# A change to a kernel

A Trainium2 kernel in raw Bass. Each change is traced through the code before it is run; then its result is given, and at the end why.

## The inputs

From the reference program:

~~~python
kernel_name = 'mk_adj_resnorm_d2_adj_r2_2b12ed'
_drawn_inputs = setup_inputs
def setup_inputs(seed: int=0):
    np.random.seed(seed)
    _w = jnp.asarray
    def _rec_inputs():
        import jax
        import jax.numpy as jnp
        _gk = jax.random.key(seed)
        x = -0.000929 + 1 * jax.random.normal(jax.random.fold_in(_gk, 1), (2048, 128), jnp.float32)
        _w = (1.0 + jnp.arange(2048, dtype=jnp.float32)) ** (-0.5)
        _w = _w / _w.mean()
        _pij = jnp.clip(0.000976562 * _w[:, None] * _w[None, :], 0.0, 1.0)
        _a = jax.random.uniform(jax.random.fold_in(_gk, 2), (2048, 2048)) < _pij
        _a = jnp.logical_or(_a, jnp.eye(2048, dtype=bool))
        _af = _a.astype(jnp.float32)
        _af = _af * jax.random.uniform(jax.random.fold_in(_gk, 3), (2048, 2048), jnp.float32, 0.05, 1)
        adj = _af
        return (x, adj)
    x, adj = _rec_inputs()
    def _L0_gnn_setup():
        import jax, jax.numpy as jnp
        import numpy as np
        N = 4096
        D = 128
        key = jax.random.key(seed)
        kx, ka, kw1, kw2 = jax.random.split(key, 4)
        x = jax.random.normal(kx, (N, D), dtype=jnp.float32)
        A = jax.random.uniform(ka, (N, N), dtype=jnp.float32)
        s = 0.05
        W1 = jax.random.normal(kw1, (D, D), dtype=jnp.float32) * s
        b1 = jnp.zeros((D,), dtype=jnp.float32)
        W2 = jax.random.normal(kw2, (D, D), dtype=jnp.float32) * s
        b2 = jnp.zeros((D,), dtype=jnp.float32)
        return {'x': x, 'A': A, 'W1': W1, 'b1': b1, 'W2': W2, 'b2': b2}
    _L0_gnn_all = _L0_gnn_setup()
    _L0_gnn_in = {k: v for k, v in _L0_gnn_all.items() if k in ('W1', 'b1', 'W2', 'b2')}
    del _L0_gnn_all
    def _L1_gnn_setup():
        import jax, jax.numpy as jnp
        import numpy as np
        N = 4096
        F_IN = 128
        FILTERS = 128
        EDGE_PROB = 0.004
        key = jax.random.key(seed)
        k_x, k_a, k_w1, k_w2, k_w3 = jax.random.split(key, 5)
        x = jax.random.normal(k_x, (N, F_IN), dtype=jnp.float32)
        A = (jax.random.uniform(k_a, (N, N)) < EDGE_PROB).astype(jnp.float32)
        scale = 1.0 / np.sqrt(F_IN)
        W1 = jax.random.normal(k_w1, (F_IN, FILTERS), dtype=jnp.float32) * scale
        W2 = jax.random.normal(k_w2, (F_IN, FILTERS), dtype=jnp.float32) * scale
        W3 = jax.random.normal(k_w3, (F_IN, FILTERS), dtype=jnp.float32) * scale
        return {'x': x, 'A': A, 'W1': W1, 'W2': W2, 'W3': W3}
    _L1_gnn_all = _L1_gnn_setup()
    _L1_gnn_in = {k: v for k, v in _L1_gnn_all.items() if k in ('W1', 'W2', 'W3')}
    del _L1_gnn_all
    return {'x': x, 'adj': adj, 'L0_gnn_W1': _L0_gnn_in['W1'], 'L0_gnn_b1': _L0_gnn_in['b1'], 'L0_gnn_W2': _L0_gnn_in['W2'], 'L0_gnn_b2': _L0_gnn_in['b2'], 'L1_gnn_W1': _L1_gnn_in['W1'], 'L1_gnn_W2': _L1_gnn_in['W2'], 'L1_gnn_W3': _L1_gnn_in['W3']}
def setup_inputs(seed=0):
    import zlib
    import numpy as np
    out = dict(_drawn_inputs(seed))
    spreads = {'L0_gnn_b1': (0.0, 0.1), 'L0_gnn_b2': (0.0, 0.1)}
    factors = {}
    for name, (base, spread) in spreads.items():
        noise = np.random.default_rng([zlib.crc32(name.encode()), seed]).standard_normal(out[name].shape)
        drawn = base * np.exp(spread * noise) if base else spread * noise
        out[name] = jnp.asarray(drawn.astype(out[name].dtype))
    for name, factor in factors.items():
        out[name] = (out[name] * factor).astype(out[name].dtype)
    return out
~~~

## The kernel

This version passes the check below.

~~~python
from contextlib import ExitStack
import concourse.bass as bass
from concourse import mybir
P = 128
N = 2048
D = 128
TILES = N // P
CHUNK = 512
CHUNKS = N // CHUNK
TPC = CHUNK // P
GROUPS = 4
STREAMED = TILES // GROUPS - 1
BLOCKS = GROUPS * STREAMED
RING = 4
HOPS = 5
NORMED = (1, 4)
WEIGHTED = (0, 2, 3, 4)
TURNED = (1, 2, 3)
POST_AT = 2
ACT_STEPS = {
    0: {2: ["evacuate"], 6: ["operand"]},
    1: {4: ["evacuate"], 10: ["operand"]},
    2: {4: ["evacuate"], 6: ["operand"]},
    3: {4: ["evacuate"], 6: ["operand"]},
    4: {4: ["evacuate"]},
}
DVE_STEPS = {
    0: {6: ["operand"]},
    1: {5: ["residual"], 6: ["stats", "moments"], 8: ["apply"], 10: ["operand"]},
    2: {6: ["operand"], 7: ["products"]},
    3: {6: ["operand"], 7: ["products"]},
    4: {6: ["products", "stats"], 7: ["moments"], 9: ["apply"]},
}
NORM_STEPS = 4
HALVES = 2
EPS = 1e-5
assert BLOCKS % RING == 0 and TPC == GROUPS == CHUNKS
F32 = mybir.dt.float32
F32R = mybir.dt.float32r
ALU = mybir.AluOpType
ACT = mybir.ActivationFunctionType
W1, W2, B1, B2 = 0, D, 2 * D, 2 * D + 1
V1 = B2 + 1
V2, V3, PARAMS = V1 + D, V1 + 2 * D, V1 + 3 * D
def graph_layers(nc: bass.Bass, a_t, x_t, x_rows, params, out_rows):
    with ExitStack() as ctx:
        def sb(name, shape, dt=F32):
            return ctx.enter_context(nc.sbuf_tensor(name, shape, dt))
        def psum(name, shape, dt=F32):
            return ctx.enter_context(nc.psum_tensor(name, shape, dt))
        def sem(name):
            return ctx.enter_context(nc.semaphore(name))
        adj = sb("adj", [P, CHUNKS, BLOCKS, CHUNK])
        resident_high = sb("resident_high", [P, CHUNKS, GROUPS, CHUNK], F32R)
        resident_low = sb("resident_low", [P, CHUNKS, GROUPS, CHUNK], F32R)
        ring_high = sb("ring_high", [P, RING, CHUNK], F32R)
        ring_low = sb("ring_low", [P, RING, CHUNK], F32R)
        operand_high = sb("operand_high", [P, 2, TILES, D], F32R)
        operand_low = sb("operand_low", [P, 2, TILES, D], F32R)
        nodes = sb("nodes", [P, TILES, D])
        par = sb("par", [P, PARAMS])
        ident = sb("ident", [P, P])
        chunk_t = sb("chunk_t", [P, CHUNK])
        stats = sb("stats", [P, TPC, 6])
        moments = sb("moments", [P, TPC, 2])
        variance = sb("variance", [P, TPC])
        exponent = sb("exponent", [P, TPC])
        rstd = sb("rstd", [P, TPC])
        xt = nodes[:].rearrange("p t d -> p (t d)")
        staged = nodes[:].rearrange("p (j t) d -> p j (t d)", j=GROUPS)
        sums = psum("sums", [P, CHUNKS, CHUNK])
        turned = psum("turned", [P, TPC, D])
        weighted = psum("weighted", [P, TPC, D])
        first_banks = [sums[:, 1, :], sums[:, 2, :], sums[:, 3, :], turned[:].rearrange("p t d -> p (t d)")]
        adj_in = [sem(f"adj_in{n}") for n in range(BLOCKS)]
        staged_in = [sem(f"staged_in{j}") for j in range(GROUPS)]
        x_t_in = [sem(f"x_t_in{g}") for g in range(CHUNKS)]
        weights_in = sem("weights_in")
        x_in = sem("x_in")
        layer_0_in = sem("layer_0_in")
        layer_1_in = sem("layer_1_in")
        ident_zero = sem("ident_zero")
        ident_ready = sem("ident_ready")
        high_ready = sem("high_ready")
        low_ready = sem("low_ready")
        block_used = sem("block_used")
        resident_high_ready = sem("resident_high_ready")
        resident_low_ready = sem("resident_low_ready")
        first_multiplied = sem("first_multiplied")
        chunk_summed = sem("chunk_summed")
        chunk_evacuated = sem("chunk_evacuated")
        post_multiplied = sem("post_multiplied")
        operand_high_ready = sem("operand_high_ready")
        taken_over = sem("taken_over")
        residual_added = sem("residual_added")
        norm_step = sem("norm_step")
        exponent_ready = sem("exponent_ready")
        rstd_ready = sem("rstd_ready")
        out_stored = sem("out_stored")
        block = ctx.enter_context(nc.Block())
        half_tiles = TPC // HALVES
        last_hop_groups = [slice(c * TPC, (c + 1) * TPC) for c in range(CHUNKS - 1)]
        last_hop_groups += [slice(t, t + half_tiles) for t in range(TILES - TPC, TILES, half_tiles)]
        last_banks = [weighted, turned]
        whole_groups = len(NORMED) * CHUNKS - 1
        def measured(n):
            if isinstance(n, int) and n > whole_groups:
                return measured(n - 1) + NORM_STEPS - 1
            return n * NORM_STEPS + 3
        def applied(n):
            return n * NORM_STEPS + NORM_STEPS if n < whole_groups else measured(whole_groups + HALVES - 1) + n - whole_groups + 1
        @block.sync
        def _(sp):
            def load_streamed(c, n):
                k = n // STREAMED * (STREAMED + 1) + n % STREAMED
                sp.dma_start(adj[:, c, n, :], a_t[c, :, k, :]).then_inc(adj_in[n], 16)
            def load_staged(c, j):
                sp.dma_start(staged[:, j, :], a_t[c, :, j * (STREAMED + 1) + STREAMED, :]).then_inc(staged_in[j], 16)
            sp.dma_start(par[:, W1:W1 + D], params[:, W1:W1 + D]).then_inc(weights_in, 16)
            for g in range(CHUNKS):
                part = slice(g * CHUNK, (g + 1) * CHUNK)
                sp.dma_start(xt[:, part], x_t[:, part]).then_inc(x_t_in[g], 16)
            for n in range(BLOCKS):
                load_streamed(0, n)
                if n % STREAMED == STREAMED - 1:
                    sp.wait_ge(first_multiplied, n // STREAMED + 1)
                    load_staged(0, n // STREAMED)
            sp.dma_start(par[:, W2:V1], params[:, W2:V1]).then_inc(layer_0_in, 16)
            for c in range(1, CHUNKS):
                for n in range(BLOCKS):
                    sp.wait_ge(adj_in[n], 16 * c)
                    load_streamed(c, n)
                    if n % STREAMED == STREAMED - 1:
                        sp.wait_ge(resident_low_ready, (c - 1) * GROUPS + n // STREAMED + 1)
                        load_staged(c, n // STREAMED)
            sp.dma_start(par[:, V1:], params[:, V1:]).then_inc(layer_1_in, 16)
            sp.wait_ge(resident_low_ready, CHUNKS * GROUPS)
            sp.dma_start(nodes[:], x_rows).then_inc(x_in, 16)
            for n, tiles in enumerate(last_hop_groups):
                sp.wait_ge(norm_step, applied(CHUNKS + n))
                sp.dma_start(out_rows[:, tiles, :], nodes[:, tiles, :]).then_inc(out_stored, 16)
            sp.wait_ge(out_stored, 16 * len(last_hop_groups))
        @block.gpsimd
        def _(pool):
            nc.gpsimd.memset(ident[:], 0.0).then_inc(ident_zero, 1)
            pool.wait_ge(ident_zero, 1)
            nc.gpsimd.affine_select(out=ident[:], in_=ident[:], compare_op=ALU.not_equal, fill=1.0, base=0,
                                    pattern=[[-1, P]], channel_multiplier=1).then_inc(ident_ready, 1)
            nc.gpsimd.memset(exponent[:], -0.5).then_inc(exponent_ready, 1)
            pool.wait_ge(exponent_ready, 1)
            with pool.Fori(0, whole_groups) as n:
                pool.wait_ge(norm_step, measured(n))
                nc.gpsimd.tensor_tensor(rstd[:], variance[:], exponent[:], ALU.pow).then_inc(rstd_ready, 1)
            for half in range(HALVES):
                part = slice(half * half_tiles, (half + 1) * half_tiles)
                pool.wait_ge(norm_step, measured(whole_groups + half))
                nc.gpsimd.tensor_tensor(rstd[:, part], variance[:, part], exponent[:, part], ALU.pow
                                        ).then_inc(rstd_ready, 1)
        @block.tensor
        def _(pe):
            def post(hop, c):
                g = hop * CHUNKS + c
                pe.wait_ge(chunk_evacuated, g + 1)
                if hop == 2:
                    pe.wait_ge(layer_1_in, 16)
                pe.wait_ge(taken_over, CHUNKS + g)
                for t in range(TPC):
                    tile = chunk_t[:, t * P:(t + 1) * P]
                    if hop in TURNED:
                        last = nc.tensor.transpose(turned[:, t, :], tile, ident[:])
                    if hop in WEIGHTED:
                        w = {0: W2, 2: V1, 3: V2, 4: V3}[hop]
                        last = nc.tensor.matmul(weighted[:, t, :], tile, par[:, w:w + D], start=True, stop=True)
                last.then_inc(post_multiplied, 1)
            def first_product(g):
                pe.wait_ge(x_t_in[g], 16)
                for t in range(TPC):
                    k = g * TPC + t
                    last = nc.tensor.matmul(first_banks[g][:, t * D:(t + 1) * D], xt[:, k * P:(k + 1) * P],
                                            par[:, W1:W1 + D], start=True, stop=True)
                last.then_inc(first_multiplied, 1)
            def chunk(hop, c, before):
                g = hop * CHUNKS + c
                for k in range(TILES):
                    j, i = k // (STREAMED + 1), k % (STREAMED + 1)
                    if isinstance(c, int) and i == 0:
                        pe.wait_ge(taken_over, hop * CHUNKS + j + 1)
                    if k == POST_AT and before:
                        post(*before)
                    y_high, y_low = operand_high[:, hop % 2, k, :], operand_low[:, hop % 2, k, :]
                    out = sums[:, c, :]
                    if i < STREAMED:
                        n = j * STREAMED + i
                        a_high, a_low = ring_high[:, n % RING, :], ring_low[:, n % RING, :]
                        pe.wait_ge(high_ready, g * BLOCKS + n + 1)
                    else:
                        a_high, a_low = resident_high[:, c, j, :], resident_low[:, c, j, :]
                        if hop == 0:
                            pe.wait_ge(resident_high_ready, c * GROUPS + j + 1)
                    nc.tensor.matmul(out, y_high, a_high, start=(k == 0), stop=False)
                    nc.tensor.matmul(out, y_low, a_high, start=False, stop=False)
                    if i < STREAMED:
                        pe.wait_ge(low_ready, g * BLOCKS + n + 1)
                    elif hop == 0:
                        pe.wait_ge(resident_low_ready, c * GROUPS + j + 1)
                    last = nc.tensor.matmul(out, y_high, a_low, start=False, stop=(k == TILES - 1))
                    if i < STREAMED:
                        last.then_inc(block_used, 1)
                last.then_inc(chunk_summed, 1)
            pe.wait_ge(weights_in, 16)
            for g in range(CHUNKS):
                first_product(g)
            pe.wait_ge(ident_ready, 1)
            for hop in range(HOPS):
                chunk(hop, 0, (hop - 1, CHUNKS - 1) if hop else None)
                with pe.Fori(1, CHUNKS) as c:
                    chunk(hop, c, (hop, c - 1))
            pe.wait_ge(taken_over, HOPS * CHUNKS + CHUNKS - 1)
            for half in range(HALVES):
                pe.wait_ge(chunk_evacuated, HOPS * CHUNKS + half)
                for t in range(half_tiles):
                    k = half * half_tiles + t
                    last = nc.tensor.matmul(last_banks[half][:, t, :], chunk_t[:, k * P:(k + 1) * P],
                                            par[:, V3:V3 + D], start=True, stop=True)
                last.then_inc(post_multiplied, 1)
        @block.scalar
        def _(act):
            def evacuate(hop, c):
                if hop == 0:
                    act.wait_ge(layer_0_in, 16)
                act.wait_ge(chunk_summed, hop * CHUNKS + c + 1)
                if hop <= 1:
                    b = (B1, B2)[hop]
                    nc.scalar.activation(chunk_t[:], sums[:, c, :], ACT.Relu, bias=par[:, b:b + 1]
                                         ).then_inc(chunk_evacuated, 1)
                else:
                    nc.scalar.activation(chunk_t[:], sums[:, c, :], ACT.Copy).then_inc(chunk_evacuated, 1)
            def post_step(n, hop, c):
                for step in ACT_STEPS[hop].get(n, ()):
                    if step == "evacuate":
                        evacuate(hop, c)
                    else:
                        operand_tiles(hop, c)
            def operand_tiles(hop, c):
                if hop == 1:
                    act.wait_ge(norm_step, (c + 1) * NORM_STEPS)
                    source = nodes[:, bass.ts(c, TPC), :]
                else:
                    act.wait_ge(post_multiplied, hop * CHUNKS + c + 1)
                    source = weighted[:] if hop == 0 else turned[:]
                nc.scalar.activation(operand_high[:, (hop + 1) % 2, bass.ts(c, TPC), :], source, ACT.Copy
                                     ).then_inc(operand_high_ready, 1)
            def first_tiles(g):
                act.wait_ge(first_multiplied, g + 1)
                nc.scalar.activation(operand_high[:, 0, g * TPC:(g + 1) * TPC, :], first_banks[g], ACT.Copy
                                     ).then_inc(operand_high_ready, 1)
            def chunk(hop, c, before):
                g = hop * CHUNKS + c
                for n in range(BLOCKS):
                    if before:
                        post_step(n, *before)
                    j, i = n // STREAMED, n % STREAMED
                    if hop == 0:
                        if i == 0 and not before:
                            first_tiles(j)
                        act.wait_ge(adj_in[n], 16 * c + 16)
                    if before or n >= RING:
                        act.wait_ge(block_used, g * BLOCKS + n - RING + 1)
                    nc.scalar.activation(ring_high[:, n % RING, :], adj[:, c, n, :], ACT.Copy).then_inc(high_ready, 1)
                    if hop == 0 and i == STREAMED - 1:
                        act.wait_ge(staged_in[j], 16 * c + 16)
                        nc.scalar.activation(resident_high[:, c, j, :], staged[:, j, :], ACT.Copy
                                             ).then_inc(resident_high_ready, 1)
            for hop in range(HOPS):
                chunk(hop, 0, (hop - 1, CHUNKS - 1) if hop else None)
                with act.Fori(1, CHUNKS) as c:
                    chunk(hop, c, (hop, c - 1))
            act.wait_ge(chunk_summed, HOPS * CHUNKS)
            for half in range(HALVES):
                part = slice(half * half_tiles * P, (half + 1) * half_tiles * P)
                nc.scalar.activation(chunk_t[:, part], sums[:, CHUNKS - 1, part], ACT.Copy).then_inc(chunk_evacuated, 1)
        @block.vector
        def _(dve):
            def residual(c):
                group = nodes[:, c * TPC:(c + 1) * TPC, :]
                dve.wait_ge(x_in, 16)
                dve.wait_ge(post_multiplied, CHUNKS + c + 1)
                nc.vector.tensor_tensor(group, turned[:], group, ALU.add).then_inc(residual_added, 1)
            def add_products(hop, c):
                group = nodes[:, bass.ts(c, TPC), :]
                dve.wait_ge(post_multiplied, hop * CHUNKS + c + 1)
                nc.vector.scalar_tensor_tensor(group, weighted[:], 1.0 / 3.0, group, ALU.mult, ALU.add
                                               ).then_inc(taken_over, 1)
            def norm_stats(tiles):
                for t, tile in enumerate(tiles):
                    last = nc.vector.bn_stats(stats[:, t, :], nodes[:, tile, :])
                last.then_inc(norm_step, 1)
            def norm_moments(n, tiles, at=0):
                dve.wait_ge(norm_step, measured(n) - 2)
                for t in range(len(tiles)):
                    last = nc.vector.bn_aggr(moments[:, at + t, :], stats[:, t, :])
                last.then_inc(norm_step, 1)
                dve.wait_ge(norm_step, measured(n) - 1)
                nc.vector.tensor_scalar(variance[:, at:at + len(tiles)], moments[:, at:at + len(tiles), 1], EPS, None,
                                        ALU.add).then_inc(norm_step, 1)
            def norm_apply(n, tiles, at=0):
                dve.wait_ge(rstd_ready, n + 1)
                for t, tile in enumerate(tiles):
                    t += at
                    last = nc.vector.tensor_scalar(nodes[:, tile, :], nodes[:, tile, :], moments[:, t, 0:1],
                                                   rstd[:, t:t + 1], ALU.subtract, ALU.mult)
                last.then_inc(norm_step, 1)
            def operand_tiles(hop, c):
                dve.wait_ge(operand_high_ready, (hop + 1) * CHUNKS + c + 1)
                high, low = (o[:, (hop + 1) % 2, bass.ts(c, TPC), :] for o in (operand_high, operand_low))
                source = {0: weighted[:], 1: nodes[:, bass.ts(c, TPC), :]}.get(hop, turned[:])
                split = nc.vector.tensor_tensor(low, source, high.bitcast(F32), ALU.subtract)
                if hop < 2:
                    split.then_inc(taken_over, 1)
            def post_step(n, hop, c):
                for step in DVE_STEPS[hop].get(n, ()):
                    if step == "residual":
                        residual(c)
                    elif step == "operand":
                        operand_tiles(hop, c)
                    elif step == "products":
                        add_products(hop, c)
                    elif step == "stats":
                        if hop == 1:
                            dve.wait_ge(residual_added, c + 1)
                        else:
                            dve.wait_ge(taken_over, (hop + 1) * CHUNKS + c + 1)
                        norm_stats(range(c * TPC, (c + 1) * TPC))
                    else:
                        n = c if hop == 1 else CHUNKS + c
                        {"moments": norm_moments, "apply": norm_apply}[step](n, range(c * TPC, (c + 1) * TPC))
            def first_tiles(g):
                dve.wait_ge(operand_high_ready, g + 1)
                high, low = (o[:, 0, g * TPC:(g + 1) * TPC, :] for o in (operand_high, operand_low))
                nc.vector.tensor_tensor(low, first_banks[g], high.bitcast(F32), ALU.subtract).then_inc(taken_over, 1)
            def chunk(hop, c, before):
                g = hop * CHUNKS + c
                for n in range(BLOCKS):
                    if before:
                        post_step(n, *before)
                    j, i = n // STREAMED, n % STREAMED
                    if hop == 0 and i == 0 and not before:
                        first_tiles(j)
                    dve.wait_ge(high_ready, g * BLOCKS + n + 1)
                    nc.vector.tensor_tensor(ring_low[:, n % RING, :], adj[:, c, n, :],
                                            ring_high[:, n % RING, :].bitcast(F32), ALU.subtract).then_inc(low_ready, 1)
                    if hop == 0 and i == STREAMED - 1:
                        dve.wait_ge(resident_high_ready, c * GROUPS + j + 1)
                        nc.vector.tensor_tensor(resident_low[:, c, j, :], staged[:, j, :],
                                                resident_high[:, c, j, :].bitcast(F32), ALU.subtract
                                                ).then_inc(resident_low_ready, 1)
            for hop in range(HOPS):
                chunk(hop, 0, (hop - 1, CHUNKS - 1) if hop else None)
                if hop in NORMED:
                    for c in range(1, CHUNKS):
                        chunk(hop, c, (hop, c - 1))
                else:
                    with dve.Fori(1, CHUNKS) as c:
                        chunk(hop, c, (hop, c - 1))
            groups = [range(t.start, t.stop) for t in last_hop_groups[-HALVES:]]
            for half, tiles in enumerate(groups):
                added = nodes[:, tiles.start:tiles.stop, :]
                dve.wait_ge(post_multiplied, HOPS * CHUNKS + half)
                nc.vector.scalar_tensor_tensor(added, last_banks[half][:, 0:half_tiles, :], 1.0 / 3.0, added,
                                               ALU.mult, ALU.add).then_inc(taken_over, 1)
                dve.wait_ge(taken_over, (HOPS + 1) * CHUNKS + half)
                norm_stats(tiles)
                norm_moments(whole_groups + half, tiles, half * half_tiles)
            for half, tiles in enumerate(groups):
                norm_apply(whole_groups + half, tiles, half * half_tiles)
def kernel(x, adj, L0_gnn_W1, L0_gnn_b1, L0_gnn_W2, L0_gnn_b2, L1_gnn_W1, L1_gnn_W2, L1_gnn_W3):
    import numpy as np
    import concourse.bacc as bacc
    from concourse.bass_utils import run_bass_kernel_spmd
    x, adj = np.asarray(x), np.asarray(adj)
    arrays = {
        "a_t": adj.reshape(CHUNKS, CHUNK, TILES, P).transpose(0, 3, 2, 1),
        "x_t": x.T,
        "x_rows": x.reshape(TILES, P, D).transpose(1, 0, 2),
        "params": np.concatenate([np.asarray(L0_gnn_W1), np.asarray(L0_gnn_W2),
                                  np.asarray(L0_gnn_b1)[:, None], np.asarray(L0_gnn_b2)[:, None],
                                  np.asarray(L1_gnn_W1), np.asarray(L1_gnn_W2), np.asarray(L1_gnn_W3)], axis=1),
    }
    arrays = {name: np.ascontiguousarray(a) for name, a in arrays.items()}
    nc = bacc.Bacc("TRN2", target_bir_lowering=False, num_devices=1, dynamic_dma_scratch_size=1024)
    ins = [nc.dram_tensor(name, a.shape, F32, kind="ExternalInput").ap() for name, a in arrays.items()]
    out_rows = nc.dram_tensor("out_rows", (P, TILES, D), F32, kind="ExternalOutput").ap()
    graph_layers(nc, *ins, out_rows)
    r = run_bass_kernel_spmd(nc, [arrays], core_ids=[0])
    return np.asarray(r.results[0]["out_rows"]).transpose(1, 0, 2).reshape(N, D)
~~~

## The check

Each version is built for the chip and then run in the instruction-level simulator with its race detector on. The run must end, and the outputs must be finite and agree with the reference within bounds. A version can fail by a data race, a semaphore race, a deadlock, NaN or inf, wrong values, a read of memory that it has not written, or a refusal by the build. The simulator fills memory that was never written with NaN and refuses most reads of bytes that still belong to an earlier tile.

## Change 1, to the kernel above

~~~diff
--- before.py
+++ after.py
@@ -19,14 +19,14 @@
 POST_AT = 2
 ACT_STEPS = {
     0: {2: ["evacuate"], 6: ["operand"]},
-    1: {4: ["evacuate"], 10: ["operand"]},
+    1: {4: ["evacuate"], 11: ["operand"]},
     2: {4: ["evacuate"], 6: ["operand"]},
     3: {4: ["evacuate"], 6: ["operand"]},
     4: {4: ["evacuate"]},
 }
 DVE_STEPS = {
     0: {6: ["operand"]},
-    1: {5: ["residual"], 6: ["stats", "moments"], 8: ["apply"], 10: ["operand"]},
+    1: {5: ["residual"], 6: ["stats"], 7: ["moments"], 9: ["apply"], 11: ["operand"]},
     2: {6: ["operand"], 7: ["products"]},
     3: {6: ["operand"], 7: ["products"]},
     4: {6: ["products", "stats"], 7: ["moments"], 9: ["apply"]},
@@ -83,7 +83,8 @@
         ident_ready = sem("ident_ready")
         high_ready = sem("high_ready")
         low_ready = sem("low_ready")
-        block_used = sem("block_used")
+        high_used = sem("high_used")
+        low_used = sem("low_used")
         resident_high_ready = sem("resident_high_ready")
         resident_low_ready = sem("resident_low_ready")
         first_multiplied = sem("first_multiplied")
@@ -179,6 +180,21 @@
                     last = nc.tensor.matmul(first_banks[g][:, t * D:(t + 1) * D], xt[:, k * P:(k + 1) * P],
                                             par[:, W1:W1 + D], start=True, stop=True)
                 last.then_inc(first_multiplied, 1)
+            def low_product(hop, c, k):
+                j, i = k // (STREAMED + 1), k % (STREAMED + 1)
+                if i < STREAMED:
+                    n = j * STREAMED + i
+                    a_low = ring_low[:, n % RING, :]
+                    pe.wait_ge(low_ready, (hop * CHUNKS + c) * BLOCKS + n + 1)
+                else:
+                    a_low = resident_low[:, c, j, :]
+                    if hop == 0:
+                        pe.wait_ge(resident_low_ready, c * GROUPS + j + 1)
+                used = nc.tensor.matmul(sums[:, c, :], operand_high[:, hop % 2, k, :], a_low,
+                                        start=False, stop=(k == TILES - 1))
+                if i < STREAMED:
+                    used.then_inc(low_used, 1)
+                return used
             def chunk(hop, c, before):
                 g = hop * CHUNKS + c
                 for k in range(TILES):
@@ -188,24 +204,21 @@
                     if k == POST_AT and before:
                         post(*before)
                     y_high, y_low = operand_high[:, hop % 2, k, :], operand_low[:, hop % 2, k, :]
-                    out = sums[:, c, :]
                     if i < STREAMED:
                         n = j * STREAMED + i
-                        a_high, a_low = ring_high[:, n % RING, :], ring_low[:, n % RING, :]
+                        a_high = ring_high[:, n % RING, :]
                         pe.wait_ge(high_ready, g * BLOCKS + n + 1)
                     else:
-                        a_high, a_low = resident_high[:, c, j, :], resident_low[:, c, j, :]
+                        a_high = resident_high[:, c, j, :]
                         if hop == 0:
                             pe.wait_ge(resident_high_ready, c * GROUPS + j + 1)
-                    nc.tensor.matmul(out, y_high, a_high, start=(k == 0), stop=False)
-                    nc.tensor.matmul(out, y_low, a_high, start=False, stop=False)
+                    nc.tensor.matmul(sums[:, c, :], y_high, a_high, start=(k == 0), stop=False)
+                    used = nc.tensor.matmul(sums[:, c, :], y_low, a_high, start=False, stop=False)
                     if i < STREAMED:
-                        pe.wait_ge(low_ready, g * BLOCKS + n + 1)
-                    elif hop == 0:
-                        pe.wait_ge(resident_low_ready, c * GROUPS + j + 1)
-                    last = nc.tensor.matmul(out, y_high, a_low, start=False, stop=(k == TILES - 1))
-                    if i < STREAMED:
-                        last.then_inc(block_used, 1)
+                        used.then_inc(high_used, 1)
+                    if k >= 1:
+                        low_product(hop, c, k - 1)
+                last = low_product(hop, c, TILES - 1)
                 last.then_inc(chunk_summed, 1)
             pe.wait_ge(weights_in, 16)
             for g in range(CHUNKS):
@@ -265,7 +278,7 @@
                             first_tiles(j)
                         act.wait_ge(adj_in[n], 16 * c + 16)
                     if before or n >= RING:
-                        act.wait_ge(block_used, g * BLOCKS + n - RING + 1)
+                        act.wait_ge(high_used, g * BLOCKS + n - RING + 1)
                     nc.scalar.activation(ring_high[:, n % RING, :], adj[:, c, n, :], ACT.Copy).then_inc(high_ready, 1)
                     if hop == 0 and i == STREAMED - 1:
                         act.wait_ge(staged_in[j], 16 * c + 16)
@@ -346,6 +359,8 @@
                     j, i = n // STREAMED, n % STREAMED
                     if hop == 0 and i == 0 and not before:
                         first_tiles(j)
+                    if before or n >= RING:
+                        dve.wait_ge(low_used, g * BLOCKS + n - RING + 1)
                     dve.wait_ge(high_ready, g * BLOCKS + n + 1)
                     nc.vector.tensor_tensor(ring_low[:, n % RING, :], adj[:, c, n, :],
                                             ring_high[:, n % RING, :].bitcast(F32), ALU.subtract).then_inc(low_ready, 1)
~~~

### Trace

1. The diff, in order.
- `ACT_STEPS[1]` moves "operand" from block 10 to 11. `DVE_STEPS[1]` moves "moments" to 7, "apply" to 9 and "operand" to 11. These touch `nodes`, `stats`, `moments`, `rstd`, the operand buffers, `norm_step` and `taken_over`.
- `block_used` is replaced by `high_used` and `low_used`.
- New `low_product(hop, c, k)` issues the third matmul of a tile, with the waits on `low_ready` and `resident_low_ready`, and increments `low_used`.
- In the PE `chunk`, the second matmul increments `high_used`. The low product of tile k-1 follows the high products of tile k, and the last one follows the loop.
- ACT's reuse wait for `ring_high` becomes `high_used`.
- DVE gains a wait on `low_used` before writing `ring_low`.

2. PE order by hand, hop 0, c=0. k=0: wait `taken_over`>=1, wait `high_ready`>=1, two matmuls on `ring_high[0]`, `high_used`=1. k=1: two matmuls on slot 1, `high_used`=2, then low(0): wait `low_ready`>=1, `low_used`=1. k=2: `high_used`=3, then low(1). k=3 is resident (j=0, i=3): wait `resident_high_ready`>=1, two matmuls, then low(2). k=4: wait `taken_over`>=2, block 3, then low(3) on `resident_low`. k=15 is resident; low(14) covers block 11, and low(15) carries `stop=True` and then `chunk_summed`. Each chunk adds 12 to both counters, which matches `g * BLOCKS`.

3. Accumulation: is the first matmul of a chunk still the only one with start? `start=(k == 0)` is on the high product of k=0, and low(0) comes after it on the same engine. The Trainium skill says matmuls start and complete in program order and PSUM writes land in issue order. The `post` between tiles writes `turned` and `weighted`, which are other banks. The group is sound. The instruction that receives `chunk_summed` is a resident product, so it has only that one increment.

4. `ring_low` reuse. DVE writes block n into slot n%4 after `dve.wait_ge(low_used, g * BLOCKS + n - RING + 1)`. For n=4, g=0 that is 1, so low(0), the only reader of `ring_low[0]`, is complete. Middle case: n=0 of g=1 waits 12-4+1=9, which is block 8 of g=0, slot 0. Last case: n=11 of g=19 waits 228+11-3=236, which is block 7 of that chunk, slot 3. Right in each case.

5. `ring_high` reuse. Who reads a slot? PE does, with two matmuls, and so does DVE: `nc.vector.tensor_tensor(ring_low[:, n % RING, :], adj[:, c, n, :], ring_high[:, n % RING, :].bitcast(F32), ALU.subtract)`. ACT rewrites the slot after `act.wait_ge(high_used, g * BLOCKS + n - RING + 1)`. That increment is on the `y_low, a_high` matmul, before which PE has waited only for `high_ready` of that block. Nothing there has waited for that block's `low_ready`.

In the earlier code `block_used` sat on the matmul behind `pe.wait_ge(low_ready, g * BLOCKS + n + 1)`, so it also vouched for DVE's read. That cover left with the removed increment.

6. Does some other wait order DVE's read of block 0 against ACT's write of block 4 in hop 0, c=0? ACT's waits up to then are `first_multiplied`>=1, `adj_in[0..2]`, `staged_in[0]`>=16, `first_multiplied`>=2, `adj_in[3]`, `adj_in[4]` and `high_used`>=1.
- `first_multiplied` comes from PE's first products, which wait on loads only.
- `staged_in[0]` comes from SP's load, sent after `first_multiplied`>=1.
- `high_used`=1 comes from k=0, where PE has seen `taken_over`>=1. DVE's `first_tiles(0)` made that increment before it issued the block 0 subtract.

None of these follows the subtract. DVE may still be waiting or reading `ring_high[0]` when ACT writes block 4 there.

7. Does it hold in the steady state? For block n, `high_used` of n-4 follows low products only up to two tiles earlier, so what PE has learned of DVE stops before block n-4. Example: hop 2, c=1, n=8. ACT waits for the high product of block 4 (k=5), and PE has by then issued low(3), a resident tile. The last `low_ready` seen is block 2's, so DVE's read of block 4 is uncovered. The operand steps wait on `post_multiplied` or `norm_step`, which is no proof for every block either. The gap is in nearly every trip; on a late DVE the subtract would use the next block's high part.

8. Deadlock from the moved steps? Tightest place: hop 2, c=0, where PE at k=12 waits `taken_over`>=12, supplied by DVE's hop 1 operand step at n=11. By then PE has issued high and low through k=10, block 8. DVE blocks 9 and 10 need `low_used` through block 6; ACT blocks 9 and 10 need `high_used` through block 6. ACT's n=11 operand step needs `norm_step` from "apply" at DVE n=9, which needs Pool's `rstd`. Both steps precede block 11 on their queues. It proceeds.

9. "stats" at 6, "moments" at 7 and "apply" at 9 keep `norm_step` in the order 1, 2, 3, 4, and the `measured(n)` waits are unchanged. The post of hop 1 at the next chunk's k=2 waits `taken_over` `CHUNKS + g`, met by n=11 of the previous trip. Each new semaphore has PE as its only incrementer, so no wait can be met by another source.

10. Weighing: the one fault is `ring_high`. ACT's overwrite of a slot is ordered after PE's reads but not after DVE's read of the same slot, first at block 4 of hop 0. The missing order is certain; wrong values would depend on timing and come after it. The forecast is that the race detector reports a data race between ACT's write and DVE's read.

Verdict before the run: it fails with a data race (chance of passing: 4 in 100).

### Result

The version failed with a data race.

~~~text
RaceCondition: Single-core race (core 0)
WRITE(ring_high) without proper synchronization with prior op READ(ring_high) which is DVE instruction #2, but this WRITE is only synchronized with DVE instructions through #1.
Prior Instruction I-2417 : DVE TensorTensor wait:S[high_ready]>=1 out=[dt.float32r@ring_low_set:[[2048, 128], [1, 512]]] in=[dt.float32@adj_set:[[24576, 128], [1, 512]], dt.float32@ring_high_set:[[2048, 128], [1, 512]]] op=AluOpType.subtract  update:S[low_ready]++1
Current Instruction I-1474 : ACT Activation wait:S[high_used]>=1 out=[dt.float32r@ring_high_set:[[2048, 128], [1, 512]]] in=[dt.float32@adj_set+2048:[[24576, 128], [1, 512]], 0, 1, 0] func=ActivationFunctionType.Copy  update:S[high_ready]++1
~~~

## Trying a fix

Steps 5 and 6 found this. ACT I-1474, reading `adj_set+2048` (block 4), has only `high_used`>=1; DVE #2, I-2417, is the block 0 subtract, and #1 is `first_tiles(0)`. ACT must also wait for that subtract's `low_ready`, so high products stay ahead of low ones.

~~~diff
--- before.py
+++ after.py
@@ -280,4 +280,5 @@
                     if before or n >= RING:
                         act.wait_ge(high_used, g * BLOCKS + n - RING + 1)
+                        act.wait_ge(low_ready, g * BLOCKS + n - RING + 1)
                     nc.scalar.activation(ring_high[:, n % RING, :], adj[:, c, n, :], ACT.Copy).then_inc(high_ready, 1)
                     if hop == 0 and i == STREAMED - 1:
~~~

Block 4 waits for `low_ready`>=1, and block 0 of the next chunk for 9, block 8 of the chunk before: each is the slot's last subtract. A cycle is the new risk, but ACT's operand step at 11 needs DVE only through "apply" at 9, and ACT block 10 needs subtract 6, which precedes it. DVE alone increments `low_ready`, in order. A hidden fault elsewhere is the small remainder; a pass is expected. Chance of passing: 94 in 100.

The patched version passed the check.

The run confirms the repair in the simulator; the patched version was not run on a chip. The wait cures the fault and adds no more order than the shared slot needs: PE's `high_used` answers for the matmuls, DVE's `low_ready` for the subtract. The change keeps its split semaphores, its delayed low products and its moved steps. It gives up only ACT's unsafe head start over DVE in `ring_high`. No other place needs the same wait.

## Why change 1 failed

The rule that decides the case is that a rewriter of a buffer must be ordered after every read of the bytes it overwrites, on whichever engine the read runs. It follows from the race message and from the Trainium skill's architecture page: engines run independently, and unsynced access to the same memory is a real hazard. Before the change, PE's wait on `low_ready` ahead of the `block_used` increment gave that order. A chip could be harmed too, if DVE lags; that was not run.

The trace in hindsight. Steps 5 and 6 decided it: they name DVE as the second reader of `ring_high`, the lost cover of `block_used`, and block 4 of hop 0 as the first overwrite.

Step 9 is false in one case: "met by n=11 of the previous trip". For c=0 of hop 1 the post waits `taken_over`>=8, and the eighth increment is hop 0's last operand step, at n=6 of that trip; for c=1 to 3 (9, 10, 11) n=11 is right. Step 7's "what PE has learned of DVE stops before block n-4" is too broad: in hop 2, c=0 the `taken_over`>=12 wait at k=12 follows DVE's subtracts through block 10, so blocks 9 and 10 there are covered; its example is right. The finding depends on neither.

The patched version passed with the moved steps, so the closings on `ring_low`, accumulation and deadlock in steps 3, 4 and 8, and step 9's order of `norm_step`, hold in the simulator.

To carry over. When a buffer-free semaphore is moved to an earlier instruction or split by consumer, list every engine that reads the buffer and check that the rewriter is still ordered after each read, including readers that the old increment covered only through another wait.
